# A change to a kernel

A Trainium2 kernel in raw Bass. Each change is traced through the code before it is run; then its result is given, and at the end why.

## The inputs

From the reference program:

~~~python
kernel_name = 'mk_decoder_preln_d4_seqx_r8_e7a077'
~~~

The reference program's inputs, by name, type and shape:

~~~text
x: float32 [8, 256, 128]
ctx_1024: float32 [8, 256, 128]
mask_Bx1xSxS2_ff0: float32 [8, 1, 256, 256]
L0_attn_w_attn: float32 [384, 128]
L0_attn_b_attn: float32 [384]
L0_attn_la_attn: float32 [32, 128]
L0_attn_lb_attn: float32 [384, 32]
L0_attn_w_proj: float32 [128, 128]
L0_attn_b_proj: float32 [128]
L0_attn_la_proj: float32 [32, 128]
L0_attn_lb_proj: float32 [128, 32]
L0_xattn_Wq: float32 [128, 128]
L0_xattn_bq: float32 [128]
L0_xattn_Wk: float32 [128, 128]
L0_xattn_bk: float32 [128]
L0_xattn_Wv: float32 [128, 128]
L0_xattn_bv: float32 [128]
L0_xattn_Wo: float32 [128, 128]
L0_xattn_bo: float32 [128]
L0_ffn_w_gate: int32 [384, 128]
L0_ffn_w_up: int32 [384, 128]
L0_ffn_w_down: int32 [128, 384]
L1_attn_Wq: float32 [128, 128]
L1_attn_Wk: float32 [128, 128]
L1_attn_Wv: float32 [128, 128]
L1_attn_Wo: float32 [128, 128]
L1_xattn_Wgq: float32 [64, 128]
L1_xattn_bgq: float32 [64]
L1_xattn_Wgk: float32 [64, 128]
L1_xattn_bgk: float32 [64]
L1_xattn_w_gate: float32 []
L1_xattn_b_gate: float32 []
L1_xattn_Wh: float32 [128, 128]
L1_xattn_bh: float32 [128]
L1_ffn_gate_w: float32 [8, 128]
L1_ffn_w1: float32 [8, 128, 512]
L1_ffn_w2: float32 [8, 512, 128]
L2_attn_Wq: float32 [128, 128]
L2_attn_Wk: float32 [128, 128]
L2_attn_Wv: float32 [128, 128]
L2_attn_Wo: float32 [128, 128]
L2_xattn_Wq: float32 [128, 128]
L2_xattn_Wk: float32 [128, 128]
L2_xattn_Wv: float32 [128, 128]
L2_ffn_gate_w: float32 [16, 128]
L2_ffn_w1: float32 [16, 128, 256]
L2_ffn_w2: float32 [16, 256, 128]
L3_xattn_wo_w: float32 [128, 128]
L3_xattn_wo_b: float32 [128]
L3_ffn_router_w: float32 [8, 128]
L3_ffn_expert_gate: float32 [8, 128, 256]
L3_ffn_expert_up: float32 [8, 128, 256]
L3_ffn_expert_down: float32 [8, 256, 128]
L3_ffn_shared_gate: float32 [128, 256]
L3_ffn_shared_up: float32 [128, 256]
L3_ffn_shared_down: float32 [256, 128]
~~~

## The kernel

This version passes the check below. Parts that the changes do not touch are left out, as marked.

~~~python
from contextlib import ExitStack
from dataclasses import dataclass
import numpy as np
import concourse.bass as bass
from concourse import mybir
F32 = mybir.dt.float32
BF16 = mybir.dt.bfloat16
I32 = mybir.dt.int32
U32 = mybir.dt.uint32
ALU = mybir.AluOpType
ACT = mybir.ActivationFunctionType
AX = mybir.AxisListType
P = 128
B, S, D = 8, 256, 128
TPB = S // P
NT = B * TPB
H, HD = 16, 8
VW = HD + 1
BIG = -1.0e30
LEAST = -3.0e38
SLOTS2 = 16 * 320
# ... lines 22 to 27 stand in the diff
        self.sem, self.n = sem, n
    def credit(self, eng):
        eng.sem_inc(self.sem, self.n)
# ... lines 31 to 39 left out
    def step(self, ins):
        ins.then_inc(self.count.sem, 1)
        self.k += 1
        self.eng.wait_ge(self.count.sem, self.count.now(self.b, self.k))
# ... lines 44 to 59 left out
        def sb(name, shape, dt=F32):
            return ctx.enter_context(nc.sbuf_tensor(name, shape, dt))
# ... lines 62 to 70 left out
        self.ident = sb("ident", [P, P])
# ... lines 72 to 113 left out
def load_and_turn(nc, mem, w, dram):
    with ExitStack() as ctx:
        sems = ctx.enter_context(Semaphores(nc))
        def sb(name, shape, dt=F32):
            return ctx.enter_context(nc.sbuf_tensor(name, shape, dt))
        def sem(name):
            return sems(name)
# ... lines 121 to 142 left out
        lane, kind = sb("lane", [P, P], I32), sb("lane_kind", [P, 3, P], I32)
        slot = sb("lane_slot", [P, 2, P])
# ... lines 145 to 192 left out
        with nc.Block() as block:
            @block.sync
            def _(sp):
                sp.dma_start(mem.x[:], dram["x"].rearrange("b (t p) d -> p (b t) d", p=P)).then_inc(first, 16)
                for dst, src in lora_loads:
                    sp.dma_start(dst, src).then_inc(s_lora, 16)
                for dst, src in ctx_loads:
                    sp.dma_start(dst, src).then_inc(s_ctx, 16)
                for dst, src in rest:
                    sp.dma_start(dst, src).then_inc(s_rest, 16)
# ... lines 203 to 267 left out
            def _(pe):
                pe.wait_ge(built, 4)
                pe.wait_ge(s_lora, 16 * len(lora_loads))
                for i, (src, dst) in enumerate(turns):
# ... lines 272 to 283 left out
                    nc.tensor.transpose(psum[i % rings][0:src.shape[1], 0:r], src, mem.ident[0:r, 0:r]).then_inc(turned, 1)
            @block.scalar
            def _(act):
# ... lines 287 to 290 left out
                for i, (src, dst) in enumerate(turns):
                    if not by_dve[i]:
                        act.wait_ge(turned, i + 1)
                        nc.scalar.copy(dst, psum[i % rings][0:src.shape[1], 0:src.shape[0]]).then_inc(moved_act, 1)
            @block.vector
            def _(dve):
# ... lines 297 to 303 left out
                nc.vector.tensor_scalar(w["low4"][:], kind[:, 2, 0:1], 4.0, None, ALU.is_equal)
                for j in range(4):
                    nc.vector.tensor_scalar(w["rows4"][:, j:j + 1], kind[:, 0, 0:1], 8.0 * j, None, ALU.is_equal)
                    last = nc.vector.tensor_scalar(w["sel4"][:, j, :], slot[:, 1, :], float(j), None, ALU.is_equal)
# ... lines 308 to 313 left out
                steps.step(nc.vector.tensor_copy(w["desc"][:], w["desc_int"][:]))
                steps.step(nc.vector.tensor_copy(w["count"][:], w["count_int"][:]))
# ... lines 316 to 321 stand in the diff
                steps.step(nc.vector.tensor_scalar(w["offset"][:], w["offset"][:], 3, None, ALU.bitwise_and))
                steps.step(nc.vector.tensor_scalar(w["same"][:], w["offset"][:], 0.0, BIG, ALU.is_gt, ALU.mult))
                dve.wait_ge(s_ctx, 16 * len(ctx_loads))
                for j in range(3):
                    nc.vector.tensor_scalar(ffn_nat[:, j, :], ffn_int[:, j, :], float(np.float32(1.0 / 127.0)), None,
# ... lines 327 to 348 left out
def blanks(w):
    def rows(buffer, n, a, b):
        return buffer[0:n, a:b].rearrange("(a p) d -> p a d", p=P)
    def zeros(n):
# ... lines 353 to 361 stand in the diff
            (w["L2_ffn_w1"], dram["L2_ffn_w1"].rearrange("e d f -> d e f")),
            (w["L2_ffn_w2"], dram["L2_ffn_w2"].rearrange("e (c f) d -> f e c d", f=P)),
# ... lines 364 to 377 left out
def quad_heads(nc, mem, w, name, *, wq, wk, wv, wo, wq_rot=None, wk_rot=None, bq=None, bk=None, bv=None, bo=None,
# ... lines 379 to 381 left out
    RING = 3
# ... lines 383 to 385 left out
    with ExitStack() as ctx:
        sems = ctx.enter_context(Semaphores(nc))
        def sb(n, shape, dt=F32):
            return ctx.enter_context(nc.sbuf_tensor(f"{name}_{n}", shape, dt))
        def ps(n):
            return ctx.enter_context(nc.psum_tensor(f"{name}_{n}", [P, 512], F32))
        def sem(n):
            return sems(f"{name}_{n}")
        h = sb("h", [P, TPB, D])
        hT = sb("hT", [P, 2, S])
# ... lines 396 to 424 left out
        with nc.Block() as block:
            if loads:
                @block.sync
                def _(sp):
                    for dst, src in loads:
                        sp.dma_start(dst, src).then_inc(w["late"], 16)
                    for dst, src in clear:
                        sp.dma_start(dst, src).then_inc(w["zeroed"], 16)
            @block.gpsimd
            def _(pool):
# ... lines 435 to 444 left out
                for b in range(B):
# ... lines 446 to 462 left out
                    if biased:
# ... lines 464 to 466 left out
                        nc.gpsimd.tensor_tensor(at, at, out_bias[:].unsqueeze(1).to_broadcast([P, TPB, D]), ALU.add).then_inc(s_biased, 1)
            @block.tensor
            def _(pe):
# ... lines 470 to 488 left out
                def queries(b):
                    pe.wait_ge(s_hT, b + 1)
                    nc.tensor.matmul(psM[:, 0:S], wq, hT[:, b % 2, :], start=True, stop=True)
                    if rope:
                        nc.tensor.matmul(psM[:, S:2 * S], wq_rot, hT[:, b % 2, :], start=True, stop=True).then_inc(s_q, 1)
                    else:
                        nc.tensor.matmul(psM[:, S:2 * S], wk, source(b), start=True, stop=True).then_inc(s_q, 1)
                def keys(b):
                    pe.wait_ge(s_rq, b + 1)
                    nc.tensor.matmul(psM[:, 0:S], wk, hT[:, b % 2, :], start=True, stop=True)
                    nc.tensor.matmul(psM[:, S:2 * S], wk_rot, hT[:, b % 2, :], start=True, stop=True).then_inc(s_k, 1)
# ... lines 500 to 514 left out
                def score(m, a):
# ... lines 516 to 545 left out
                def logits(b, n, a):
# ... lines 547 to 647 left out
                for b in range(B):
                    for n in range(SLOTS):
# ... lines 650 to 654 left out
                        if i + 2 > RING:
                            pe.wait_ge(s_prob, i + 2 - RING)
# ... lines 657 to 701 left out
            def _(act):
# ... lines 703 to 709 left out
                nc.scalar.copy(wo_rows[:], psN[:, P:3 * P].rearrange("p (a n) -> p a n", a=2)).then_inc(s_rows_kept, 1)
                def keep_h(b):
# ... lines 712 to 714 left out
                    nc.scalar.copy(hT[:, b % 2, :], psM[:, 0:S]).then_inc(s_hT, 1)
                def keep_qk(b):
# ... lines 717 to 722 left out
                    for dst, at, bias, done in ((kT, psM[:, S:2 * S], bk, s_kT), (qT, psM[:, 0:S], bq, s_qT)):
                        if bias is None:
                            nc.scalar.copy(dst[:, b % 3, :], at).then_inc(done, 1)
                        else:
                            nc.scalar.activation(dst[:, b % 3, :], at, ACT.Identity, bias=w["bias_cols"][:, bias:bias + 1]).then_inc(done, 1)
                def keep_raw(b):
# ... lines 729 to 731 left out
                    nc.scalar.copy(raw[:], O).then_inc(s_raw, 1)
# ... lines 733 to 744 left out
                for b in range(B):
                    for n in range(SLOTS):
                        for a in range(2):
# ... lines 748 to 752 left out
                            nc.scalar.activation(probs[:, half, a, k, :], psL[i % RING][:], ACT.Exp, scale=scale).then_inc(s_prob, 1)
# ... lines 754 to 876 left out
def masked_heads(nc, mem, w, name, *, wo, bo, dram_mask, probs_at):
    SLOTS, ITEMS, SLOT = 8, 16, 32
    RING, PARTS = 3, 3
    SCORE_AT = ((0, 0), (0, 1), (2, 0), (2, 1), (2, 2), (2, 3), (0, 2), (0, 3))
    with ExitStack() as ctx:
        sems = ctx.enter_context(Semaphores(nc))
        def sb(n, shape, dt=F32):
            return ctx.enter_context(nc.sbuf_tensor(f"{name}_{n}", shape, dt))
        def ps(n):
            return ctx.enter_context(nc.psum_tensor(f"{name}_{n}", [P, 512], F32))
        def sem(n):
            return sems(f"{name}_{n}")
# ... lines 889 to 916 left out
        with nc.Block() as block:
            @block.sync
            def _(sp):
                for b in range(B):
                    if b >= 2:
                        sp.wait_ge(s_red, ITEMS * (b - 1))
                        sp.wait_ge(s_split, b - 1)
                    sp.dma_start(mrow[:, b % 2, :, :], dram_mask[b, 0, :, :].rearrange("(t p) k -> p t k", p=P)).then_inc(s_mask[b % 2], 16)
# ... lines 925 to 979 left out
            def _(pe):
# ... lines 981 to 998 left out
                def score(m, a):
# ... lines 1000 to 1016 left out
                def logits(b, n, a):
# ... lines 1018 to 1265 left out
def stick_heads(nc, mem, w, name, *, wq, wk, wv, wo, probs_at, scale):
# ... lines 1267 to 1269 left out
    with ExitStack() as ctx:
        sems = ctx.enter_context(Semaphores(nc))
        def sb(n, shape, dt=F32):
            return ctx.enter_context(nc.sbuf_tensor(f"{name}_{n}", shape, dt))
        def ps(n):
            return ctx.enter_context(nc.psum_tensor(f"{name}_{n}", [P, 512], F32))
        def sem(n):
            return sems(f"{name}_{n}")
        h = sb("h", [P, TPB, D])
        hT = sb("hT", [P, 2, S])
# ... lines 1280 to 1307 left out
        with nc.Block() as block:
# ... lines 1309 to 1336 left out
            def _(pe):
# ... lines 1338 to 1375 left out
                def logits(s):
# ... lines 1377 to 1642 left out
def lone_head(nc, mem, w, name, kind):
# ... lines 1644 to 1646 left out
    HB, TB = 4, 3
    with ExitStack() as ctx:
        sems = ctx.enter_context(Semaphores(nc))
        def sb(n, shape, dt=F32):
            return ctx.enter_context(nc.sbuf_tensor(f"{name}_{n}", shape, dt))
        def ps(n):
            return ctx.enter_context(nc.psum_tensor(f"{name}_{n}", [P, 512], F32))
        def sem(n):
            return sems(f"{name}_{n}")
        h, hT = sb("h", [P, HB, TPB, D]), sb("hT", [P, TB, S])
# ... lines 1657 to 1673 left out
        s_y, s_yt, s_yT, s_out, s_x = sem("y_ready"), sem("y_turned"), sem("yT_ready"), sem("out_done"), sem("x_done")
# ... lines 1675 to 1681 left out
        with nc.Block() as block:
# ... lines 1683 to 1691 left out
            def _(pe):
# ... lines 1693 to 1716 left out
                def score(b):
# ... lines 1718 to 1881 left out
            def _(dve):
# ... lines 1883 to 1925 left out
                def divide(b):
# ... lines 1927 to 1929 left out
                    nc.vector.tensor_tensor(y[:, b % 2, :, :], psO[0][:, 0:S].rearrange("p (t d) -> p t d", t=TPB),
                                            rec[:, b % 2, :].unsqueeze(2).to_broadcast([P, TPB, D]), ALU.mult).then_inc(s_y, 1)
# ... lines 1932 to 1980 left out
def normalize_and_turn(nc, mem, w, name, hT, h_all=None, router=None):
    with ExitStack() as ctx:
        sems = ctx.enter_context(Semaphores(nc))
        def sb(n, shape, dt=F32):
            return ctx.enter_context(nc.sbuf_tensor(f"{name}_{n}", shape, dt))
# ... lines 1986 to 1989 left out
        psR = ctx.enter_context(nc.psum_tensor(f"{name}_psR", [P, 512], F32))
# ... lines 1991 to 1995 left out
        with nc.Block() as block:
            @block.vector
            def _(dve):
# ... lines 1999 to 2009 left out
                def batch(b, final):
# ... lines 2011 to 2013 left out
                    if router:
                        gate, n, logits = router
# ... lines 2016 to 2021 left out
            def _(pe):
# ... lines 2023 to 2031 left out
                def batch(b, final):
                    if not final:
                        turn(b + 1)
                    if router:
                        gate, n, logits = router
# ... lines 2037 to 2045 left out
            def _(act):
                for c in (s_hT, s_all):
                    c.credit(act)
                with act.Fori(0, B) as b:
# ... lines 2050 to 2053 left out
                    nc.scalar.copy(part[:], psT[:, 0:S]).then_inc(s_hT.sem, 1)
                    act.wait_ge(s_hT.sem, s_hT.now(b, 1))
                    mem.settle(act)
                    nc.scalar.copy(hT[:, bass.ds(b * S, S)], part[:]).then_inc(s_all.sem, 1)
def experts(nc, mem, w, name, members, func, gates=None, stats=True):
# ... lines 2059 to 2066 left out
        def sb(n, shape, dt=F32):
            return ctx.enter_context(nc.sbuf_tensor(f"{name}_{n}", shape, dt))
# ... lines 2069 to 2167 left out
def turn_and_route(nc, mem, w, name, gate, n, logits, hT=None, h_all=None):
    CHUNK = 4
    CHUNKS = NT // CHUNK
    with ExitStack() as ctx:
        sems = ctx.enter_context(Semaphores(nc))
        def sb(name_, shape, dt=F32):
            return ctx.enter_context(nc.sbuf_tensor(f"{name}_{name_}", shape, dt))
        def ps(name_):
            return ctx.enter_context(nc.psum_tensor(f"{name}_{name_}", [P, 512], F32))
        def sem(name_):
            return sems(f"{name}_{name_}")
        if h_all is None:
            h_all = sb("h", [P, NT, D])
        if hT is None:
            hT = sb("hT", [P, NT * P])
# ... lines 2183 to 2185 left out
        with nc.Block() as block:
            @block.scalar
            def _(act):
# ... lines 2189 to 2192 left out
                for c in range(CHUNKS):
                    act.wait_ge(s_turned, c + 1)
                    nc.scalar.copy(hT[:, c * 512:(c + 1) * 512], psT[c][:]).then_inc(s_hT, 1)
            @block.vector
            def _(dve):
                for c in range(CHUNKS):
# ... lines 2199 to 2204 left out
                    nc.vector.tensor_tensor(h_all[:, at, :], h_all[:, at, :],
                                            mem.rstd[:, at].unsqueeze(2).to_broadcast([P, CHUNK, D]), ALU.mult).then_inc(s_h, 1)
                dve.wait_ge(s_routed, CHUNKS)
                nc.vector.tensor_copy(logits[:], psR[:, 0:NT * n].rearrange("p (t e) -> p t e", e=n)).then_inc(s_logits, 1)
# ... lines 2209 to 2223 left out
def choose_by_expert(nc, mem, w, name, logits, place, place_rows, gate_rows, E, keep):
    with ExitStack() as ctx:
        sems = ctx.enter_context(Semaphores(nc))
        def sb(n, shape, dt=F32):
            return ctx.enter_context(nc.sbuf_tensor(f"{name}_{n}", shape, dt))
        def sem(n):
            return sems(f"{name}_{n}")
# ... lines 2231 to 2233 left out
        rows, left = sb("rows", [R, S]), [sb(f"left{i}", [R, S]) for i in range(2)]
        best, mark, marked = sb("best", [R, 8]), sb("mark", [R, S]), sb("marked", [P, TPB, R])
        psR = ctx.enter_context(nc.psum_tensor(f"{name}_psR", [P, 512], F32))
# ... lines 2237 to 2239 left out
        s_mark, s_marked, s_ranked = sem("marks_ready"), sem("marks_kept"), sem("ranked")
        with nc.Block() as block:
            @block.vector
            def _(dve):
# ... lines 2244 to 2260 left out
                nc.vector.tensor_copy(marked[:], psC[:, 0:TPB * R].rearrange("p (t r) -> p t r", t=TPB)).then_inc(s_marked, 1)
                steps.step(nc.vector.tensor_tensor(gate_rows[:], mark[:], rows[:], ALU.mult))
                dve.wait_ge(s_ranked, 1)
                dve.wait_ge(s_marked, 1)
# ... lines 2265 to 2272 left out
            def _(pe):
# ... lines 2274 to 2281 left out
                pe.wait_ge(s_marked, 1)
# ... lines 2283 to 2288 left out
def chosen_experts(nc, mem, w, name, h_all, place, place_rows, gate_rows, w1, w2, spread_at, E, keep):
    CHUNKS, PAIRS = w1.shape[2] // P, B // 2
    R = B * E
    with ExitStack() as ctx:
        sems = ctx.enter_context(Semaphores(nc))
        def sb(n, shape, dt=F32):
            return ctx.enter_context(nc.sbuf_tensor(f"{name}_{n}", shape, dt))
        def ps(n):
            return ctx.enter_context(nc.psum_tensor(f"{name}_{n}", [P, 512], F32))
        def sem(n):
            return sems(f"{name}_{n}")
# ... lines 2300 to 2303 left out
        psU, psY, psB, psX = ([ps(f"{n}{i}") for i in range(2)] for n in ("psU", "psY", "psB", "psX"))
        s_pick, s_in, s_inner = sem("picked"), sem("gathered"), sem("inner_ready")
        s_up, s_hid, s_down, s_y = sem("up_done"), sem("hidden_ready"), sem("down_done"), sem("y_ready")
        s_wide, s_gate, s_put, s_out, s_x, s_bn = sem("widened"), sem("gates_wide"), sem("put_ready"), sem("out_done"), sem("x_done"), sem("stats_done")
        with nc.Block() as block:
            @block.vector
            def _(dve):
# ... lines 2311 to 2323 left out
                def add(b):
                    dve.wait_ge(s_out, b + 1)
                    xb = mem.x[:, b * TPB:(b + 1) * TPB, :]
                    nc.vector.tensor_tensor(xb, xb, psX[b % 2][:, 0:S].rearrange("p (t d) -> p t d", t=TPB), ALU.add).then_inc(s_x, 1)
# ... lines 2328 to 2347 left out
            def _(pe):
# ... lines 2349 to 2372 left out
                def down(e):
                    pe.wait_ge(s_hid, (e + 1) * CHUNKS)
                    if e >= 2:
                        pe.wait_ge(s_y, e - 1)
# ... lines 2377 to 2404 left out
                pe.wait_ge(s_y, E)
# ... lines 2406 to 2408 left out
            def _(act):
                act.preload_act_table(ACT.Gelu)
                def keep_y(e):
                    act.wait_ge(s_down, e + 1)
                    nc.scalar.copy(inner[:, e, :], psY[e % 2][:]).then_inc(s_y, 1)
                def keep_gates(i):
# ... lines 2415 to 2417 left out
                    nc.scalar.copy(wide[:, i % 2, :], psB[i % 2][:, S:2 * S]).then_inc(s_gate, 1)
                for b in range(B):
                    act.wait_ge(s_in, b + 1)
                    nc.scalar.copy(inner[:, :, b * keep:(b + 1) * keep], psX[b % 2][:].rearrange("p (e k) -> p e k", e=E)).then_inc(s_inner, 1)
# ... lines 2422 to 2440 left out
def slots_of_two(nc, mem, w, name, logits, rows, slot, E, capacity):
    with ExitStack() as ctx:
        sems = ctx.enter_context(Semaphores(nc))
        def sb(n, shape, dt=F32):
            return ctx.enter_context(nc.sbuf_tensor(f"{name}_{n}", shape, dt))
        def sem(n):
            return sems(f"{name}_{n}")
# ... lines 2448 to 2451 left out
        total, rank, at, fits = (sb(n, [P, NT, 1]) for n in ("total", "rank", "at", "fits"))
        ahead = sb("ahead", [P, NT, E])
        psR = ctx.enter_context(nc.psum_tensor(f"{name}_psR", [P, 2, NT, E], F32))
        chain, e_done, ranked, counted = sem("chain"), sem("exp_done"), sem("ranked"), sem("counted")
        with nc.Block() as block:
            @block.scalar
            def _(act):
                act.preload_act_table_set("natural_log_exp_and_others")
                nc.scalar.activation(probs[:], logits[:], ACT.Exp, scale=-1.0).then_inc(e_done, 1)
# ... lines 2461 to 2484 left out
                    steps.step(nc.vector.tensor_copy(rows[:, i, :, D], w["token"][:, i, :]))
# ... lines 2486 to 2496 left out
                    steps.step(nc.vector.tensor_tensor(at[:], at[:], w["token"][:, i, :].unsqueeze(2), ALU.subtract))
                    steps.step(nc.vector.tensor_tensor(at[:], at[:], fits[:], ALU.mult))
                    steps.step(nc.vector.tensor_tensor(at[:], at[:], w["token"][:, i, :].unsqueeze(2), ALU.add))
                    steps.step(nc.vector.tensor_scalar(slot[:, i, :], at[:, :, 0], float(E * capacity), None, ALU.add))
def slot_experts(nc, mem, w, name, rows, slot, w1, w2, packed, unpacked, E, capacity):
    PAIRS, CHUNKS = E // 2, w1.shape[2] // P
    TILES = 2 * capacity // P
    UNITS = 2 * CHUNKS
    with ExitStack() as ctx:
        sems = ctx.enter_context(Semaphores(nc))
        def sb(n, shape, dt=F32):
            return ctx.enter_context(nc.sbuf_tensor(f"{name}_{n}", shape, dt))
        def ps(n):
            return ctx.enter_context(nc.psum_tensor(f"{name}_{n}", [P, 512], F32))
        def sem(n):
            return sems(f"{name}_{n}")
        xe, xT = sb("rows", [P, 3, TILES, ROW2]), sb("rowsT", [P, 2, 2 * capacity])
        hid, y = sb("hidden", [P, 2, UNITS, capacity]), sb("y", [P, 2, TILES, D])
        side, ids = sb("side", [P, PAIRS, TILES, 2]), sb("ids", [P, PAIRS, TILES], U32)
        back_rows = sb("back_rows", [P, 2, NT, D])
        psX, psU, psY = [ps(f"psX{i}") for i in range(2)], [ps(f"psU{i}") for i in range(3)], [ps(f"psY{i}") for i in range(2)]
        s_scatter, s_load, s_store = sem("scattered"), [sem(f"rows_loaded{i}") for i in range(3)], [sem(f"y_stored{i}") for i in range(2)]
        s_turned, s_xT, s_up, s_hid, s_down, s_y = (sem(n) for n in (
# ... lines 2520 to 2522 left out
        def rows_of(buffer, c):
            return buffer[2 * capacity * c:2 * capacity * (c + 1), :].rearrange("(t p) d -> p t d", p=P)
        with nc.Block() as block:
            @block.gpsimd
            def _(pool):
                pool.wait_ge(w["zeroed"], 16 * len(blanks(w)))
                for t in range(NT):
                    for i in range(2):
                        nc.gpsimd.indirect_dma_start(packed, bass.IndirectOffsetOnAxis(ap=slot[:, i, t:t + 1], axis=0),
                                                     rows[:, i, t, :], None).then_inc(s_scatter, 16)
                for c in range(PAIRS):
                    pool.wait_ge(s_y, c + 1)
                    for t in range(TILES):
                        nc.gpsimd.indirect_dma_start(unpacked, bass.IndirectOffsetOnAxis(ap=ids[:, c, t:t + 1], axis=0),
                                                     y[:, c % 2, t, :], None).then_inc(s_store[c % 2], 16)
            @block.sync
            def _(sp):
                def load(c):
                    if c >= 3:
                        sp.wait_ge(s_turned, c - 2)
                        sp.wait_ge(s_side, c - 2)
                    sp.dma_start(xe[:, c % 3, :, :], rows_of(packed, c)).then_inc(s_load[c % 3], 16)
                sp.wait_ge(s_scatter, 16 * 2 * NT)
                for c in range(PAIRS):
                    load(c)
                for i in range(2):
                    sp.wait_ge(s_store[i], 16 * TILES * (PAIRS // 2))
                for b in range(B):
                    for i in range(2):
                        first = i * B * S + b * S
                        sp.dma_start(back_rows[:, i, b * TPB:(b + 1) * TPB, :],
                                     unpacked[first:first + S, :].rearrange("(t p) d -> p t d", p=P)).then_inc(s_back[b], 16)
            @block.tensor
            def _(pe):
# ... lines 2557 to 2563 left out
                def up(c):
                    pe.wait_ge(s_xT, c + 1)
                    for k in range(UNITS):
# ... lines 2567 to 2570 left out
                        nc.tensor.matmul(psU[u % 3][:, 0:capacity], w1[:, 2 * c + j, f * P:(f + 1) * P],
                                         xT[:, c % 2, j * capacity:(j + 1) * capacity], start=True, stop=True).then_inc(s_up, 1)
                def down(c):
                    pe.wait_ge(s_hid, UNITS * (c + 1))
                    if c >= 1:
                        pe.wait_ge(s_y, c)
# ... lines 2577 to 2613 left out
            def _(dve):
                def keep_rows(c):
# ... lines 2616 to 2619 left out
                    nc.vector.tensor_copy(side[:, c, :, :], xe[:, c % 3, :, D:ROW2]).then_inc(s_side, 1)
                    nc.vector.tensor_copy(xT[:, c % 2, 0:4 * P], psX[0][:])
                    nc.vector.tensor_copy(xT[:, c % 2, 4 * P:TILES * P], psX[1][:, 0:(TILES - 4) * P]).then_inc(s_xT, 1)
                def keep_y(c):
                    dve.wait_ge(s_down, c + 1)
                    if c >= 2:
                        dve.wait_ge(s_store[c % 2], 16 * TILES * (c // 2))
# ... lines 2627 to 2631 left out
                    last.then_inc(s_y, 1)
                def add(b):
                    dve.wait_ge(s_back[b], 16 * 2)
                    at = slice(b * TPB, (b + 1) * TPB)
                    for i in range(2):
                        nc.vector.tensor_tensor(mem.x[:, at, :], mem.x[:, at, :], back_rows[:, i, at, :], ALU.add).then_inc(s_x, 1)
# ... lines 2638 to 2650 left out
                        keep_rows(c + 1)
                    if c >= 1:
                        keep_y(c - 1)
# ... lines 2654 to 2667 stand in the diff
    ONE = every.shape[1] // (E + 1)
    UP, DOWN = FF, 2 * FF
    with ExitStack() as ctx:
        sems = ctx.enter_context(Semaphores(nc))
        def sb(n, shape, dt=F32):
            return ctx.enter_context(nc.sbuf_tensor(f"{name}_{n}", shape, dt))
        def ps(n):
            return ctx.enter_context(nc.psum_tensor(f"{name}_{n}", [P, 512], F32))
        def sem(n):
            return sems(f"{name}_{n}")
        wide = [P, NT, E]
        top, key, equal, one = sb("top", [P, NT, 1]), sb("key", [P, NT, 1]), sb("equal", wide), sb("onehot", wide)
        score, rank = sb("score", [P, NT]), sb("rank", [P, NT, 1])
        before = [sb(f"ahead{i}", [P, 8 + NT, E]) for i in range(2)]
        ends = [sb(f"ends{i}", [P, 1, 4 + E]) for i in range(2)]
        used = sb("used", [P, 1, E], I32)
# ... lines 2684 to 2690 stand in the diff
        psG, psU, psY = ([ps(f"{n}{i}") for i in range(2)] for n in ("psG", "psU", "psY"))
        psR, psX = ps("psR"), ps("psX")
        chain, e_done, s_one, s_ranked = sem("chain"), sem("exp_done"), sem("chosen"), sem("ranked")
        s_scaled, s_slot, s_offset, s_scatter = sem("rows_scaled"), sem("slots_ready"), sem("offsets_ready"), sem("scattered")
        s_load, s_store = [sem(f"rows_loaded{j}") for j in range(GROUPS)], sem("y_stored")
# ... lines 2696 to 2702 stand in the diff
        def rows_of(buffer, j):
            g = group(j)
            return buffer[P * g[0]:P * (g[-1] + 1), :].rearrange("(t p) d -> p t d", p=P)
        def down_group(i):
            return i // CHUNK
# ... lines 2708 to 2737 stand in the diff
                    at = slice(c * CHUNK, (c + 1) * CHUNK)
                    sp.dma_start(final[:, at, :], mem.x[:, at, :]).then_inc(s_out, 16)
                sp.wait_ge(s_out, 16 * CHUNKS)
            @block.tensor
            def _(pe):
                def shared_up(c):
                    for f in range(PARTS):
                        if c >= 1:
                            pe.wait_ge(s_hid, PARTS * (c - 1) + f + 1)
                        nc.tensor.matmul(psG[f][:], common[:, f * P:(f + 1) * P], hT[:, c * WIDE:(c + 1) * WIDE], start=True, stop=True)
                        nc.tensor.matmul(psU[f][:], common[:, UP + f * P:UP + (f + 1) * P], hT[:, c * WIDE:(c + 1) * WIDE], start=True, stop=True).then_inc(s_up, 1)
                def shared_down(c):
# ... lines 2750 to 2752 left out
                    for t in range(CHUNK):
                        for f in range(PARTS):
                            last = nc.tensor.matmul(psY[c % 2][:, t * D:(t + 1) * D], hid[:, c % 2, f, t * P:(t + 1) * P],
                                                    common[:, DOWN + f * D:DOWN + (f + 1) * D],
                                                    start=f == 0, stop=f == PARTS - 1)
                    last.then_inc(s_down, 1)
                def turn(j):
                    pe.wait_ge(s_load[j], 16)
# ... lines 2761 to 2767 stand in the diff
                    pe.wait_ge(s_xT, j + 1)
                    if i < 2:
# ... lines 2770 to 2772 left out
                    pe.wait_ge(s_mine, i + 1)
                    rows, own = xT[:, j % 2, k * P:(k + 1) * P], mine[:, i % RING, :]
# ... lines 2775 to 2777 left out
                        last = nc.tensor.matmul(psU[i % 2][:, f * P:(f + 1) * P], own[:, UP + f * P:UP + (f + 1) * P], rows, start=True, stop=True)
                    last.then_inc(s_tup, 1)
# ... lines 2780 to 2785 stand in the diff
                        else:
                            pe.wait_ge(s_add, CHUNKS)
                    for f in range(PARTS):
                        last = nc.tensor.matmul(psY[j % 2][:, k * D:(k + 1) * D], hid[:, i % 2, 0, f * P:(f + 1) * P],
                                                mine[:, i % RING, DOWN + f * D:DOWN + (f + 1) * D], start=f == 0, stop=f == PARTS - 1)
                    last.then_inc(s_tdown, 1)
# ... lines 2792 to 2801 left out
                for i in range(TILES + 1):
                    if i < TILES:
                        if i % CHUNK == 0 and down_group(i) + 1 < GROUPS:
                            turn(down_group(i) + 1)
                        tile_up(i)
                    if i >= 1:
# ... lines 2808 to 2813 stand in the diff
                for c in range(CHUNKS):
                    for f in range(PARTS):
                        u = PARTS * c + f
                        act.wait_ge(s_up, u + 1)
# ... lines 2818 to 2823 stand in the diff
                        if i < 2:
                            act.wait_ge(s_hid, PARTS * CHUNKS)
# ... lines 2826 to 2831 stand in the diff
                        act.wait_ge(s_tdown, i)
                        nc.scalar.copy(y[:, g[0]:g[-1] + 1, :], psY[j % 2][:, 0:len(g) * D].rearrange("p (t d) -> p t d", d=D)).then_inc(s_y, 1)
            @block.vector
            def _(dve):
# ... lines 2836 to 2843 left out
                def shared_add(c):
                    dve.wait_ge(s_down, c + 1)
# ... lines 2846 to 2853 stand in the diff
                    nc.vector.tensor_copy(xT[:, j % 2, 0:n], psX[:, 0:n]).then_inc(s_xT, 1)
                def tile_hidden(i):
                    dve.wait_ge(s_tact, i + 1)
                    if i >= 2:
                        dve.wait_ge(s_tdown, i - 1)
# ... lines 2859 to 2864 stand in the diff
                    nc.vector.memset(before[i][:, 0:8, :], 0.0)
                    last = nc.vector.memset(ends[i][:, :, 0:4], 0.0)
                steps.step(last)
                dve.wait_ge(e_done, 1)
                steps.step(nc.vector.tensor_scalar(score[:], score[:], 1.0, None, ALU.add))
                steps.step(nc.vector.reciprocal(score[:], score[:]))
# ... lines 2871 to 2877 left out
                steps.step(nc.vector.tensor_scalar(used[:], ahead[:, 7 + NT:8 + NT, :], float(P - 1), None, ALU.add))
# ... lines 2879 to 2886 left out
                steps.step(nc.vector.tensor_tensor(equal[:], equal[:], one[:], ALU.mult))
                steps.step(nc.vector.tensor_reduce(rank[:], equal[:], AX.X, ALU.add))
# ... lines 2889 to 2895 stand in the diff
                steps.step(nc.vector.tensor_reduce(expert[:], past[:], AX.X, ALU.add))
                nc.vector.tensor_scalar(offset[:], expert[:, :, 0], float(E - 1), float(ONE), ALU.min, ALU.mult).then_inc(s_offset, 1)
                for c in range(CHUNKS + 1):
                    if c < CHUNKS:
# ... lines 2900 to 2913 stand in the diff
    with ExitStack() as ctx:
        def sb(name, shape, dt=F32):
            return ctx.enter_context(nc.sbuf_tensor(name, shape, dt))
        mem = Mem(nc, ctx)
# ... lines 2918 to 2939 left out
        w["offset"] = sb("offset", [P, P], I32)
        w["sel"], w["nm"] = sb("sel", [P, H, P], BF16), sb("neg_max", [P, S], BF16)
        w["rows"] = sb("head_rows", [P, H])
# ... lines 2943 to 2945 left out
        w["neg_tri"], w["neg_ones"], w["ones"], w["earlier"] = (sb(n, [P, P]) for n in ("neg_tri", "neg_ones", "ones", "earlier"))
        w["count"], w["count_int"] = sb("count_from_one", [P, GN]), sb("count_int", [P, GN], I32)
# ... lines 2948 to 2957 stand in the diff
        at, tb = w["causal"][:], w["trinity"]
        causal = Hidden(at, None, at, (at, None, at))
        trinity = Hidden(tb[:, 0, 0:P], tb[:, 1, 0:P], tb[:, 1, P:S], (tb[:, 0, 0:P], tb[:, 1, 0:P], tb[:, 1, P:S]))
        qk = float(HD) ** -0.5
        W0 = w["L0_attn_w_attn"]
        quad_heads(nc, mem, w, "L0a", wq=W0[:, 0:P], wk=W0[:, P:2 * P], wv=W0[:, 2 * P:3 * P], wo=w["L0_attn_w_proj"][:],
                   bq=0, bk=1, bv=2, bo=0, mask=causal, scale=qk, loads=first_experts(w, dram),
                   clear=blanks(w))
        quad_heads(nc, mem, w, "L0x", wq=w["L0_xattn_Wq"][:], wk=w["L0_xattn_Wk"][:], wv=w["L0_xattn_Wv"][:],
                   wo=w["L0_xattn_Wo"][:], bq=3, bk=4, bv=5, bo=1, cross=True, mask=trinity, scale=qk)
        with nc.sbuf_tensor("hT0", [P, NT * P], F32) as hT:
            normalize_and_turn(nc, mem, w, "L0n", hT)
# ... lines 2970 to 2974 left out
        with nc.sbuf_tensor("h1", [P, NT, D], F32) as h_all, nc.sbuf_tensor("logits1", [P, NT, 8], F32) as logits, \
                nc.sbuf_tensor("place1", [P, TPB, B * 8], F32) as place, nc.sbuf_tensor("place_rows1", [B * 8, S], BF16) as place_rows, \
                nc.sbuf_tensor("gate_rows1", [B * 8, S], F32) as gate_rows:
            turn_and_route(nc, mem, w, "L1n", w["L1_ffn_gate_w"][:], 8, logits, h_all=h_all)
            choose_by_expert(nc, mem, w, "L1r", logits, place, place_rows, gate_rows, 8, keep)
            chosen_experts(nc, mem, w, "L1f", h_all, place, place_rows, gate_rows, w["L1_ffn_w1"], w["L1_ffn_w2"],
# ... lines 2981 to 2985 left out
        with nc.sbuf_tensor("h2", [P, 2, NT, ROW2], F32) as rows, nc.sbuf_tensor("logits2", [P, NT, 16], F32) as logits, \
                nc.sbuf_tensor("slot2", [P, 2, NT], U32) as slot:
            turn_and_route(nc, mem, w, "L2n", w["L2_ffn_gate_w"][:], 16, logits, h_all=rows[:, 0, :, 0:D])
            slots_of_two(nc, mem, w, "L2r", logits, rows, slot, 16, capacity)
# ... lines 2990 to 2999 stand in the diff
        "L0_ffn_w_up", "L0_ffn_w_down", "L1_attn_Wq", "L1_attn_Wk", "L1_attn_Wv", "L1_attn_Wo", "L1_xattn_Wgq",
        "L1_xattn_bgq", "L1_xattn_Wgk", "L1_xattn_bgk", "L1_xattn_w_gate", "L1_xattn_b_gate", "L1_xattn_Wh",
        "L1_xattn_bh", "L1_ffn_gate_w", "L1_ffn_w1", "L1_ffn_w2", "L2_attn_Wq", "L2_attn_Wk", "L2_attn_Wv", "L2_attn_Wo",
        "L2_xattn_Wq", "L2_xattn_Wk", "L2_xattn_Wv", "L2_ffn_gate_w", "L2_ffn_w1", "L2_ffn_w2", "L3_xattn_wo_w",
        "L3_xattn_wo_b", "L3_ffn_router_w", "L3_ffn_expert_gate", "L3_ffn_expert_up", "L3_ffn_expert_down",
        "L3_ffn_shared_gate", "L3_ffn_shared_up", "L3_ffn_shared_down"]
ROPE_BASE = 10000.0
def rope_table():
    inv = (1.0 / ROPE_BASE ** (np.arange(0, HD, 2, dtype=np.float32) / HD)).astype(np.float32)
    angle = np.outer(np.arange(S, dtype=np.float32), inv).astype(np.float32)
    angle = np.concatenate([angle, angle], axis=1).T
# ... lines 3011 to 3027 left out
~~~

## The check

Each version is built for the chip and then run in the instruction-level simulator with its race detector on. The run must end, and the outputs must be finite and agree with the reference within bounds. A version can fail by a data race, a semaphore race, a deadlock, NaN or inf, wrong values, a read of memory that it has not written, or a refusal by the build. The simulator fills memory that was never written with NaN and refuses most reads of bytes that still belong to an earlier tile.

## Change 1, to the kernel above

~~~diff
--- before.py
+++ after.py
@@ -22,6 +22,7 @@
 ROWS2 = SLOTS2 + 2 * B * S
 ROW2 = P + 2
 TILES3 = B * S // P + 7
+ROW3 = P + 2
 EPS = 1e-5
 class Count:
     def __init__(self, sem, n):
@@ -316,6 +317,7 @@
                 steps.step(nc.vector.tensor_copy(w["token"][:], w["token_int"][:]))
                 steps.step(nc.vector.memset(w["blank"][:], 0.0))
                 steps.step(nc.vector.tensor_copy(w["blank"][:, :, 0], w["blank_int"][:]))
+                steps.step(nc.vector.tensor_scalar(w["blank"][:, :, 2], w["blank"][:, :, 0], float(-B * S), None, ALU.add))
                 steps.step(nc.vector.tensor_copy(w["tile_at"][:], w["tile_int"][:]))
                 steps.step(nc.vector.tensor_scalar(w["slot_int"][:], lane[:, 0:1], GN - 1, None, ALU.bitwise_and))
                 steps.step(nc.vector.tensor_scalar(w["slot_col"][:], w["slot_int"][:], 1.0, None, ALU.add))
@@ -353,9 +355,10 @@
         return w["zeros"][:].unsqueeze(1).to_broadcast([P, n // P, D])
     return [
         (rows(w["packed"], SLOTS2, 0, D), zeros(SLOTS2)),
-        (rows(w["packed"], SLOTS2, D, ROW2), w["blank"][:]),
+        (rows(w["packed"], SLOTS2, D, ROW2), w["blank"][:, :, 0:2]),
         (rows(w["unpacked"], 2 * B * S, 0, D), zeros(2 * B * S)),
         (rows(w["sorted"], TILES3 * P, 0, D), zeros(TILES3 * P)),
+        (rows(w["sorted"], TILES3 * P, D, ROW3), w["blank"][:, 0:TILES3, 2:4]),
     ]
 def last_experts(w, dram):
     return [
@@ -2654,14 +2657,14 @@
                 for b in range(B):
                     add(b)
                     stats(b)
-def one_expert(nc, mem, w, name, hT, h_all, logits, packed, unpacked, out, E):
+def one_expert(nc, mem, w, name, hT, rows, logits, packed, unpacked, out, E):
     CHUNK = 4
     CHUNKS = NT // CHUNK
     WIDE = CHUNK * P
     TILES = NT + E - 1
     GROUPS = (TILES + CHUNK - 1) // CHUNK
     FF = w["L3_ffn_gate"].shape[2]
-    RING = 3
+    RING = 4
     PARTS = FF // P
     SHIFTS = (1, 2, 4, 8)
     every = w["L3_experts"]
@@ -2684,7 +2687,8 @@
         slot = sb("slot", [P, NT], U32)
         past, expert, offset = sb("past", [P, TILES, E]), sb("expert", [P, TILES, 1]), sb("expert_offset", [P, TILES], I32)
         act_out, hid = sb("act_out", [P, 2, WIDE]), sb("hidden", [P, 2, PARTS, WIDE])
-        xe, xT, y = sb("rows", [P, TILES, D]), sb("rowsT", [P, 2, WIDE]), sb("y", [P, TILES, D])
+        xe, xT, y = sb("rows", [P, TILES, ROW3]), sb("rowsT", [P, 2, WIDE]), sb("y", [P, TILES, D])
+        ids = sb("ids", [P, TILES], U32)
         back_rows = sb("back_rows", [P, NT, D])
         mine = sb("weights", [P, RING, ONE])
         common = every[:, E * ONE:(E + 1) * ONE]
@@ -2696,7 +2700,8 @@
         s_up, s_act, s_hid, s_down, s_add = (sem(n) for n in ("up_done", "act_ready", "hidden_ready", "down_done", "shared_added"))
         s_turned, s_xT, s_back, s_x, s_out = (sem(n) for n in ("rows_turned", "rowsT_ready", "rows_back", "x_done", "stored"))
         s_tup, s_tact, s_thid, s_tdown, s_y = (sem(n) for n in ("tile_up", "tile_act", "tile_hidden", "tile_down", "y_ready"))
-        s_mine = sem("weights_copied")
+        s_mine, s_down_mine = sem("up_weights_copied"), sem("down_weights_copied")
+        s_ids, s_marked = sem("ids_ready"), sem("rows_marked")
         backs = [s_back] + [sem(f"rows_back{c}") for c in range(1, CHUNKS)]
         def group(j):
             return range(CHUNK * j, min(CHUNK * (j + 1), TILES))
@@ -2708,30 +2713,29 @@
         with nc.Block() as block:
             @block.gpsimd
             def _(pool):
+                pool.wait_ge(w["zeroed"], 16 * len(blanks(w)))
+                pool.wait_ge(s_marked, 1)
                 pool.wait_ge(s_slot, 1)
                 for t in range(NT):
                     if t % CHUNK == 0:
                         pool.wait_ge(s_scaled, t // CHUNK + 1)
                     nc.gpsimd.indirect_dma_start(packed, bass.IndirectOffsetOnAxis(ap=slot[:, t:t + 1], axis=0),
-                                                 h_all[:, t, :], None).then_inc(s_scatter, 16)
-                pool.wait_ge(s_offset, 1)
+                                                 rows[:, t, :], None).then_inc(s_scatter, 16)
                 for i in range(TILES):
-                    at = pool.value_load(offset[0:1, i:i + 1], min_val=0, max_val=(E - 1) * ONE)
-                    if i >= RING:
-                        pool.wait_ge(s_tdown, i - RING + 1)
-                    nc.gpsimd.tensor_copy(mine[:, i % RING, :], every[:, bass.ds(at, ONE)]).then_inc(s_mine, 1)
-                pool.wait_ge(s_store, 16 * GROUPS)
-                for t in range(NT):
-                    nc.gpsimd.indirect_dma_start(back_rows[:, t, :], None, unpacked,
-                                                 bass.IndirectOffsetOnAxis(ap=slot[:, t:t + 1], axis=0)).then_inc(backs[t // CHUNK], 16)
+                    if i % CHUNK == 0:
+                        pool.wait_ge(s_ids, i // CHUNK + 1)
+                        pool.wait_ge(s_y, i // CHUNK + 1)
+                    nc.gpsimd.indirect_dma_start(unpacked, bass.IndirectOffsetOnAxis(ap=ids[:, i:i + 1], axis=0),
+                                                 y[:, i, :], None).then_inc(s_store, 16)
             @block.sync
             def _(sp):
                 sp.wait_ge(s_scatter, 16 * NT)
                 for j in range(GROUPS):
                     sp.dma_start(xe[:, group(j)[0]:group(j)[-1] + 1, :], rows_of(packed, j)).then_inc(s_load[j], 16)
-                for j in range(GROUPS):
-                    sp.wait_ge(s_y, j + 1)
-                    sp.dma_start(rows_of(unpacked, j), y[:, group(j)[0]:group(j)[-1] + 1, :]).then_inc(s_store, 16)
+                sp.wait_ge(s_store, 16 * TILES)
+                for c in range(CHUNKS):
+                    sp.dma_start(back_rows[:, c * CHUNK:(c + 1) * CHUNK, :],
+                                 unpacked[c * WIDE:(c + 1) * WIDE, :].rearrange("(t p) d -> p t d", p=P)).then_inc(backs[c], 16)
                 final = out.rearrange("b (t p) d -> p (b t) d", p=P)
                 for c in range(CHUNKS):
                     sp.wait_ge(s_x, c + 1)
@@ -2761,7 +2765,7 @@
                     if j >= 1:
                         pe.wait_ge(s_xT, j)
                     for k, i in enumerate(group(j)):
-                        last = nc.tensor.transpose(psX[:, k * P:(k + 1) * P], xe[:, i, :], mem.ident[:])
+                        last = nc.tensor.transpose(psX[:, k * P:(k + 1) * P], xe[:, i, 0:D], mem.ident[:])
                     last.then_inc(s_turned, 1)
                 def tile_up(i):
                     j, k = divmod(i, CHUNK)
@@ -2780,6 +2784,7 @@
                 def tile_down(i):
                     j, k = divmod(i, CHUNK)
                     pe.wait_ge(s_thid, i + 1)
+                    pe.wait_ge(s_down_mine, i + 1)
                     if k == 0:
                         if j >= 2:
                             pe.wait_ge(s_y, j - 1)
@@ -2808,6 +2813,11 @@
                         tile_down(i - 1)
             @block.scalar
             def _(act):
+                def own_up(i):
+                    at = act.value_load(offset[0:1, i:i + 1], min_val=0, max_val=(E - 1) * ONE)
+                    if i >= RING:
+                        act.wait_ge(s_tup, i - RING + 1)
+                    nc.scalar.copy(mine[:, i % RING, 0:DOWN], every[:, bass.ds(at, DOWN)]).then_inc(s_mine, 1)
                 act.wait_ge(chain, 1)
                 nc.scalar.activation(score[:], top[:, :, 0], ACT.Exp, scale=-1.0).then_inc(e_done, 1)
                 act.preload_act_table(ACT.Silu)
@@ -2818,6 +2828,9 @@
                         if u >= 2:
                             act.wait_ge(s_hid, u - 1)
                         nc.scalar.activation(act_out[:, f, :], psG[f][:], ACT.Silu).then_inc(s_act, 1)
+                act.wait_ge(s_offset, 1)
+                for i in range(RING - 1):
+                    own_up(i)
                 for i in range(TILES + 1):
                     if i < TILES:
                         act.wait_ge(s_tup, i + 1)
@@ -2826,6 +2839,8 @@
                         else:
                             act.wait_ge(s_thid, i - 1)
                         nc.scalar.activation(act_out[:, i % 2, 0:FF], psG[i % 2][:, 0:FF], ACT.Silu).then_inc(s_tact, 1)
+                        if i + RING - 1 < TILES:
+                            own_up(i + RING - 1)
                     if i >= 1 and (i % CHUNK == 0 or i == TILES):
                         j = (i - 1) // CHUNK
                         g = group(j)
@@ -2846,8 +2861,15 @@
                     at = slice(c * CHUNK, (c + 1) * CHUNK)
                     nc.vector.tensor_tensor(mem.x[:, at, :], mem.x[:, at, :], psY[c % 2][:].rearrange("p (t d) -> p t d", d=D),
                                             ALU.add).then_inc(s_add, 1)
+                def own_down(i):
+                    at = dve.value_load(offset[0:1, i:i + 1], min_val=0, max_val=(E - 1) * ONE)
+                    if i >= RING:
+                        dve.wait_ge(s_tdown, i - RING + 1)
+                    nc.vector.tensor_copy(mine[:, i % RING, DOWN:ONE], every[:, bass.ds(at + DOWN, ONE - DOWN)]).then_inc(s_down_mine, 1)
                 def keep_rows(j):
                     dve.wait_ge(s_turned, j + 1)
+                    at = slice(group(j)[0], group(j)[-1] + 1)
+                    nc.vector.tensor_copy(ids[:, at], xe[:, at, D]).then_inc(s_ids, 1)
                     if j >= 2:
                         dve.wait_ge(s_tup, CHUNK * (j - 1))
                     n = len(group(j)) * P
@@ -2859,6 +2881,7 @@
                     else:
                         dve.wait_ge(s_down, CHUNKS)
                     nc.vector.tensor_tensor(hid[:, i % 2, 0, 0:FF], act_out[:, i % 2, 0:FF], psU[i % 2][:, 0:FF], ALU.mult).then_inc(s_thid, 1)
+                nc.vector.tensor_copy(rows[:, :, D:ROW3], w["token"][:, 0, :].unsqueeze(2).to_broadcast([P, NT, 2])).then_inc(s_marked, 1)
                 first_best(nc, steps, w, logits[:], top[:], equal[:], key[:], one[:], E)
                 dve.sem_inc(s_one, 1)
                 for i in range(2):
@@ -2889,7 +2912,7 @@
                 nc.vector.tensor_copy(slot[:], rank[:, :, 0]).then_inc(s_slot, 1)
                 for c in range(CHUNKS):
                     at = slice(c * CHUNK, (c + 1) * CHUNK)
-                    nc.vector.tensor_tensor(h_all[:, at, :], h_all[:, at, :], score[:, at].unsqueeze(2).to_broadcast([P, CHUNK, D]),
+                    nc.vector.tensor_tensor(rows[:, at, 0:D], rows[:, at, 0:D], score[:, at].unsqueeze(2).to_broadcast([P, CHUNK, D]),
                                             ALU.mult).then_inc(s_scaled, 1)
                 steps.step(nc.vector.tensor_tensor(past[:], w["tile_at"][:].unsqueeze(2).to_broadcast([P, TILES, E]),
                                                    stops.to_broadcast([P, TILES, E]), ALU.is_ge))
@@ -2900,14 +2923,19 @@
                         shared_hidden(c)
                     if c >= 1:
                         shared_add(c - 1)
+                dve.wait_ge(s_offset, 1)
+                for i in range(RING - 1):
+                    own_down(i)
                 keep_rows(0)
                 for i in range(TILES):
                     if i % CHUNK == 0 and i // CHUNK + 1 < GROUPS:
                         keep_rows(i // CHUNK + 1)
                     tile_hidden(i)
+                    if i + RING - 1 < TILES:
+                        own_down(i + RING - 1)
                 for c in range(CHUNKS):
                     at = slice(c * CHUNK, (c + 1) * CHUNK)
-                    dve.wait_ge(backs[c], 16 * CHUNK)
+                    dve.wait_ge(backs[c], 16)
                     dve.wait_ge(s_add, c + 1)
                     nc.vector.tensor_tensor(mem.x[:, at, :], mem.x[:, at, :], back_rows[:, at, :], ALU.add).then_inc(s_x, 1)
 def decoder(nc, dram, out):
@@ -2948,10 +2976,11 @@
         w["slot_col"], w["slot_int"] = sb("slot_column", [P, 1]), sb("slot_int", [P, 1], I32)
         w["desc"], w["desc_int"] = sb("desc", [P, 16]), sb("desc_int", [P, 16], I32)
         w["token"], w["token_int"], w["zeros"] = sb("token", [P, 2, NT]), sb("token_int", [P, 2, NT], I32), sb("zeros", [P, D])
-        w["blank"], w["blank_int"] = sb("blank_ids", [P, SLOTS2 // P, 2]), sb("blank_int", [P, SLOTS2 // P], I32)
+        w["blank"], w["blank_int"] = sb("blank_ids", [P, SLOTS2 // P, 4]), sb("blank_int", [P, SLOTS2 // P], I32)
         w["tile_at"], w["tile_int"] = sb("tile_at", [P, NT + 7]), sb("tile_int", [P, NT + 7], I32)
         w["packed"], w["unpacked"] = (nc.dram_tensor(n, (ROWS2, d), F32, kind="Internal").ap() for n, d in (("packed_rows", ROW2), ("unpacked_rows", D)))
-        w["sorted"] = nc.dram_tensor("sorted_rows", (TILES3 * P, D), F32, kind="Internal").ap()
+        w["sorted"] = nc.dram_tensor("sorted_rows", (TILES3 * P, ROW3), F32, kind="Internal").ap()
+        w["results"] = nc.dram_tensor("result_rows", (B * S + TILES3 * P, D), F32, kind="Internal").ap()
         w["zeroed"] = ctx.enter_context(nc.semaphore("rows_zeroed"))
         w["late"] = ctx.enter_context(nc.semaphore("experts_loaded"))
         load_and_turn(nc, mem, w, dram)
@@ -2990,10 +3019,10 @@
             slot_experts(nc, mem, w, "L2f", rows, slot, w["L2_ffn_w1"], w["L2_ffn_w2"], w["packed"], w["unpacked"], 16, capacity)
         lone_head(nc, mem, w, "L3a", "dilated")
         masked_heads(nc, mem, w, "L3x", wo=w["L3_xattn_wo_w"][:], bo=3, dram_mask=dram["mask_Bx1xSxS2_ff0"], probs_at=w["scores"][:])
-        with nc.sbuf_tensor("hT3", [P, NT * P], F32) as hT, nc.sbuf_tensor("h3", [P, NT, D], F32) as h_all, \
+        with nc.sbuf_tensor("hT3", [P, NT * P], F32) as hT, nc.sbuf_tensor("h3", [P, NT, ROW3], F32) as rows, \
                 nc.sbuf_tensor("logits3", [P, NT, 8], F32) as logits:
-            turn_and_route(nc, mem, w, "L3n", w["L3_ffn_router_w"][:], 8, logits, hT=hT, h_all=h_all)
-            one_expert(nc, mem, w, "L3f", hT, h_all, logits, w["sorted"], w["unpacked"][0:TILES3 * P, :], out, 8)
+            turn_and_route(nc, mem, w, "L3n", w["L3_ffn_router_w"][:], 8, logits, hT=hT, h_all=rows[:, :, 0:D])
+            one_expert(nc, mem, w, "L3f", hT, rows, logits, w["sorted"], w["results"], out, 8)
 _INS = ["x", "ctx_1024", "mask_Bx1xSxS2_ff0", "L0_attn_w_attn", "L0_attn_b_attn", "L0_attn_la_attn", "L0_attn_lb_attn",
         "L0_attn_w_proj", "L0_attn_b_proj", "L0_attn_la_proj", "L0_attn_lb_proj", "L0_xattn_Wq", "L0_xattn_bq",
         "L0_xattn_Wk", "L0_xattn_bk", "L0_xattn_Wv", "L0_xattn_bv", "L0_xattn_Wo", "L0_xattn_bo", "L0_ffn_w_gate",
~~~

### Trace

1. Hunks in order.
 - `ROW3 = P + 2` is 130.
 - Setup writes `blank[:, :, 2]`.
 - `blanks` slices `blank` to columns 0:2 and gains a fifth entry, `sorted` columns 128:130 from `blank[:, 0:23, 2:4]`.
 - `one_expert` takes `rows` for `h_all`, and `RING` goes 3 to 4.
 - `xe` becomes [128, 23, 130], and `ids` [128, 23] U32 is new.
 - Semaphores `s_down_mine`, `s_ids`, `s_marked` are new, and `s_mine` now counts the up part.
 - Pool loses the weight copies and the gather, and gains waits and 23 indirect stores.
 - Sync loses the six `unpacked` stores and gains four `back_rows` loads.
 - PE transposes `xe[:, i, 0:D]` and waits `s_down_mine`.
 - ACT gains `own_up`; DVE gains `own_down`, an `ids` copy and the marking copy.
 - The `backs` wait drops to 16.
 - In `decoder`, `blank` is 4 wide, `sorted` 130 wide, `results` is new with 2048 + 2944 = 4992 rows, and `h3` is 130 wide.

2. Blank ids. `memset(w["blank"][:], 0.0)` fills all four columns, then column 0 is copied, then column 2 = column 0 + (−2048). Each is inside `steps.step`, so each is waited for. Columns 2 and 3 are therefore written before the DMA, which is issued in a later block. The iota of `blank_int` is left out. `ROWS2 = SLOTS2 + 2 * B * S`, together with the use of column 0 as a destination in `unpacked`, fits 4096 + row, giving 2048 + row here. The last row of `sorted` then gives 2048 + 2943 = 4991, in bounds of 4992. The source `[P, 23, 2]` matches `rows(..., TILES3 * P, D, ROW3)` as [128, 23, 2].

3. Does the fifth clear upset the count? The clear loop does one `then_inc(w["zeroed"], 16)` per entry: 80. Both waits use `16 * len(blanks(w))` = 80, and the semaphore is never cleared in the printed lines. A repeated wait on Pool is met. The clears of columns 0:128 and 128:130 name disjoint bytes.

4. Marking. `rows[:, :, D:ROW3]` gets `token[:, 0, :]` broadcast to [128, 16, 2]. `token` lives in `decoder` and is filled in `load_and_turn`. The same token column names the destination in the L2 path, which reads back row `i * B * S + b * S + t * 128 + p`, so token 0 is t·128 + p. Columns 0:128 come from `turn_and_route` through `h_all=rows[:, :, 0:D]`, an AP form already used for L2. Scaling touches 0:D only, so DVE's unwaited neighbours do not overlap. Pool waits `s_marked` 1, `s_slot` 1 and `s_scaled` t//4 + 1 before reading `rows[:, t, :]`. All 130 columns are written and ordered before the scatter.

5. Sorted rows. Pool holds the scatter until `zeroed` reaches 80; sync holds the loads until `s_scatter` is 256. The loads thus follow both writers. `xe` groups 0 to 4 have four tiles, group 5 has 20..22, and each load carries 130 columns. The Trainium skill states that only full DMA completion orders a dependent DMA; each wait here is for the full total.

6. `ids`. `keep_rows(j)` waits `s_turned` j + 1, which PE posts after `pe.wait_ge(s_load[j], 16)`, so the load is ordered before DVE's read of `xe[:, at, D]`. It is fp32 to U32 with values below 4992, exact. Pool at i = 0 waits `s_ids` 1 and `s_y` 1; at i = 12, 4 and 4; at i = 20, 6 and 6. `y` is written by ACT group by group and never rewritten, so the stores read finished bytes.

7. Are two rows of `results` given the same id? Real slots carry distinct tokens, padding slots distinct blank ids from 2048 up. Every token has one slot, so rows 0..2047 are all written. Sync waits `s_store` 16·23 = 368, the whole total, and loads each 512-row chunk into four tiles with `"(t p) d -> p t d"`. Row t·128 + p matches the token. No read of an unwritten row remains. One DMA per chunk makes `backs[c]` 16, which is what DVE waits for.

8. Up weights. ACT waits `s_offset` 1 and copies tiles 0, 1, 2 into slots 0, 1, 2. After activation i it issues `own_up(i + 3)`.
 - i = 0: tile 3 into slot 3, no wait.
 - i = 1: tile 4 into slot 0, waiting `s_tup` 1; tile 0 is done and ACT already waited for 2.
 - i = 10: tile 13 into slot 1, `s_tup` 10 frees tile 9.
 - i = 19: tile 22 into slot 2, `s_tup` 19 frees tile 18.

 PE reads gate and up columns inside 0:DOWN after `s_mine` i + 1. The Trainium skill says matmuls complete in program order, so the last one's increment covers the group's reads.

9. Down weights. DVE copies DOWN:ONE, disjoint from ACT's part. `own_down(4)` follows `tile_hidden(1)` and waits `s_tdown` 1; `own_down(13)` waits 10; `own_down(22)` waits 19, with slot 2 last used by tile 18. PE reads after `s_down_mine` i + 1. The end address is at + DOWN + (ONE − DOWN), at most E·ONE, inside the nine expert blocks of `every`.

10. Can these waits form a cycle? Take DVE after `tile_hidden(i)`, waiting for down(i − 1). PE reaches that after up(i), which needs `own_up(i)`, issued after ACT's activation i − 3, and the group's xT. For i = 4, `keep_rows(1)` ran at i = 0, before. Down(i − 1) needs hidden i − 1 and `own_down(i − 1)`, both earlier on DVE. At i = 4, ACT issues `own_up(7)` on a met wait, then waits `s_tdown` 4; DVE has passed `tile_hidden(3)` with `own_down(6)` needing only 3. `turn(2)` needs `s_xT` 2, from `keep_rows(1)`. At the end ACT's i = 23 waits `s_tdown` 23, then posts `s_y` 6; Pool, sync and DVE follow in a line. `s_offset` is posted before the shared loop, so ACT is not held by its own work. No cycle.

11. Legality. ACT and DVE copy SBUF to SBUF with a register offset in the free dimension; the code already uses `bass.ds` on a ScalarE copy. The skill lists copy in every activation set, so Silu stays usable. Both engines' `value_load` sits behind the wait for `s_offset`. The load of `every` is not visible, but the old Pool made its first reads of it with only DVE-derived waits, and ACT and DVE both wait `s_offset`. `at + DOWN` adds register work on DVE, 23 times; the register allocation is not printed, a residual risk of refusal.

12. Space. `psG` indexed by `f` with two buffers suggests FF = 256 and ONE = 768, so one more slot is 3072 bytes per partition; `xe`, `ids`, `rows` and `blank` add under 1 KiB. The total cannot be formed. PSUM is unchanged, and the new copies read SBUF only.

13. Weighing. The riskiest new access is the ring reuse of `mine` split over two engines, closed by `act.wait_ge(s_tup, i - RING + 1)` and `dve.wait_ge(s_tdown, i - RING + 1)`. Next is the read of `results`, closed by `s_store` 368. No fault follows from the printed lines; what remains is register or SBUF refusal in parts left out. The forecast is a pass.

Verdict before the run: it passes the check (chance of passing: 80 in 100).

### Result

The version passed the check. It also gave the right result on a Trainium2 chip.

## Why change 1 passed

A near version deadlocked:

~~~text
DeadlockException: Deadlock detected!
simulate(): machine quiescent with 5 timeline(s) still parked — deadlock:
  The program has branches, so an instruction said to be still to come may never run.
  Core 0: DVE is stuck at I-19762 (EventSemaphore, just before kernel.py:2940): L3f_rows_back (Sem125) is 16 and must be >= 64. Everything found on this core that adds to it has run; SP I-18369 (DMACopy, kernel.py:2737) is the last in program order.
[cut]
~~~

From that version to this one:

~~~diff
--- before.py
+++ after.py
@@ -2936,5 +2936,5 @@
                 for c in range(CHUNKS):
                     at = slice(c * CHUNK, (c + 1) * CHUNK)
-                    dve.wait_ge(backs[c], 16 * CHUNK)
+                    dve.wait_ge(backs[c], 16)
                     dve.wait_ge(s_add, c + 1)
                     nc.vector.tensor_tensor(mem.x[:, at, :], mem.x[:, at, :], back_rows[:, at, :], ALU.add).then_inc(s_x, 1)
~~~

The place where it could most easily have broken is the count on `backs[c]`. Before the change Pool gathered `back_rows` with one indirect DMA per tile, `.then_inc(backs[t // CHUNK], 16)`, so four tiles brought each chunk's semaphore to 64, and DVE waited for `16 * CHUNK`. The change replaces these with one sync load per chunk, `.then_inc(backs[c], 16)`, so each semaphore ends at 16. The line that keeps it right is `dve.wait_ge(backs[c], 16)`.

The near version differs only there: it kept `16 * CHUNK`. Its message says `L3f_rows_back` "is 16 and must be >= 64", that everything found that adds to it has run, and that SP's DMACopy is the last. That semaphore is `backs[0]`, so DVE stops at c = 0, `s_x` never rises, and the final store waits for ever.

The rule comes from the code and the message: a wait may ask for no more than the increments that remain. That 16 also suffices comes from the Trainium skill: a DMA's full 16 means all its data landed, and each `backs[c]` has one DMA. The loads themselves follow `sp.wait_ge(s_store, 16 * TILES)`, 368, the total of 23 stores.

The trace in hindsight. The forecast was right. Step 7 decided it: "One DMA per chunk makes `backs[c]` 16, which is what DVE waits for", the line the near version lacks. Recounted: 23 · 16 = 368, 5 · 16 = 80, 16 · 16 = 256, 2048 + 2944 = 4992, and the ring waits 1, 10 and 19 hold. Step 2 rested on the left-out iota and the fit of column 0; step 4 on the left-out iota of `token_int`; step 12 on a guessed FF of 256; step 11 left register allocation open. The pass settles that the build accepts the registers and space, and that ids and tokens give right values; the chip run gave the right result too.

To carry over. When per-tile DMAs are replaced by one DMA per chunk, recount every wait on their semaphore against the increments that remain, and check that the new single DMA is itself ordered after all writers of what it reads.
